# A change to a kernel

A Trainium2 kernel in raw Bass. Each change is traced through the code before it is run; then its result is given, and at the end why.

## The inputs

From the reference program:

~~~python
kernel_name = 'mk_pixart_resid_d4_seqx_r8_c10e00'
~~~

The reference program's inputs, by name, type and shape:

~~~text
x: float32 [64, 64, 128]
ctx_1024: float32 [64, 64, 128]
condB_tau: float32 [64]
fside_BxS2_0: float32 [64, 64]
condB_pt: float32 [64]
_lenS2: int32 [64]
L0_xcond_Wq: float32 [128, 128]
L0_xcond_bq: float32 [128]
L0_xcond_Wk: float32 [128, 128]
L0_xcond_bk: float32 [128]
L0_xcond_Wv: float32 [128, 128]
L0_xcond_bv: float32 [128]
L0_xcond_Wo: float32 [128, 128]
L0_xcond_bo: float32 [128]
L0_ffn_g_info: float32 [12, 2, 128]
L0_ffn_W_qkv: float32 [128, 384]
L0_ffn_W_proj: float32 [128, 128]
L0_ffn_b_proj: float32 [128]
L1_xcond_Wq: float32 [128, 128]
L1_xcond_bq: float32 [128]
L1_xcond_Wk: float32 [128, 128]
L1_xcond_bk: float32 [128]
L1_xcond_Wv: float32 [128, 128]
L1_xcond_bv: float32 [128]
L1_xcond_Wo: float32 [128, 128]
L1_xcond_bo: float32 [128]
L1_ffn_Wg: float32 [128, 8]
L1_ffn_We: float32 [128, 128]
L1_ffn_be: float32 [128]
L2_xcond_W_a: float32 [128, 128]
L2_xcond_W_c: float32 [128, 256]
L2_ffn_gate_w: float32 [128, 8]
L2_ffn_sh_gate: float32 [128, 256]
L2_ffn_sh_up: float32 [128, 256]
L2_ffn_sh_down: float32 [256, 128]
L2_ffn_rt_gate: float32 [8, 128, 256]
L2_ffn_rt_up: float32 [8, 128, 256]
L2_ffn_rt_down: float32 [8, 256, 128]
L3_xcond_Wq: float32 [128, 128]
L3_xcond_bq: float32 [128]
L3_xcond_Wk: float32 [128, 128]
L3_xcond_bk: float32 [128]
L3_xcond_Wv: float32 [128, 128]
L3_xcond_bv: float32 [128]
L3_xcond_Wo: float32 [128, 128]
L3_xcond_bo: float32 [128]
L3_ffn_Wr: float32 [8, 128]
L3_ffn_br: float32 [8]
L3_ffn_W1: float32 [8, 512, 128]
L3_ffn_b1: float32 [8, 512]
L3_ffn_W2: float32 [8, 128, 512]
L3_ffn_b2: float32 [8, 128]
~~~

## The kernel

This version passes the check below. Parts that the changes do not touch are left out, as marked.

~~~python
from contextlib import ExitStack
import numpy as np
import concourse.bass as bass
from concourse import mybir
from concourse.alu_op_type import AluOpType as ALU
ACT = mybir.ActivationFunctionType
AX = mybir.AxisListType
F32 = mybir.dt.float32
BF16 = mybir.dt.bfloat16
I32 = mybir.dt.int32
U32 = mybir.dt.uint32
B, S, D = 64, 64, 128
H, E = 16, 8
G = H // 2
TOK = B * S
TILES = TOK // 128
CHUNK = 512
CHUNKS = TOK // CHUNK
# ... lines 19 to 32 left out
CST = [("ident", 128), ("v_mask", 16), ("add_left", 128), ("head4", HPR), ("heads_pad", 48),
# ... lines 34 to 36 left out
       ("idx_col", 1), ("half_f", 128), ("slot_no", SLOTS), ("row_no", TILES), ("spare_row", SLOTS)]
# ... lines 38 to 42 left out
def constants():
# ... lines 44 to 47 left out
    parts = {
# ... lines 49 to 56 left out
        "not_first": np.tile(np.arange(TILES) > 0, NE)[None, :] + 0 * p[:, None],
# ... lines 58 to 65 left out
        "row_no": 128 * (SLOTS + np.arange(TILES))[None, :] + p[:, None],
# ... lines 67 to 69 left out
def wait_reuse(eng, semaphore, value):
    if not isinstance(value, int) or value > 0:
        eng.wait_ge(semaphore, value)
def pipeline(eng, count, period, lag, step):
    first = -(-max(lag + 1, period) // period)
    for k in range(first * period):
        step(k, k // period, k % period, lambda l, k=k: k - l >= 0)
    with eng.Fori(first, count // period) as turn:
        for u in range(period):
            step(turn * period + u, turn, u, lambda l: True)
    for k in range(count, count + lag):
        step(k, k // period, k % period, lambda l, k=k: k - l < count)
def unrolled(count, lag, step):
    for k in range(count + lag):
        step(k, k // 2, k % 2, lambda l, k=k: 0 <= k - l < count)
def build(nc, a, out):
    ctx = ExitStack()
    with ctx:
# ... lines 88 to 93 left out
        X = sb("X", [128, TILES, D])
        ctxT = sb("ctxT", [128, TOK])
        QT = sb("QT", [128, TILES * (D + 2)])
        ROW = [D + 2, D + 1]
        rows_of_x = [QT[:, 0:TILES * w].rearrange("p (t d) -> p t d", d=w) for w in ROW]
        KT = sb("KT", [128, TOK])
# ... lines 100 to 133 left out
        stats = sb("stats", [128, TILES, 6])
        lnw = sb("lnw", [128, 6, TILES])
        rstd = sb("rstd", [128, TILES])
        nmr = sb("nmr", [128, TILES])
# ... lines 138 to 141 left out
        tau_s = sb("tau_s", [128, B])
# ... lines 143 to 151 left out
        rt = sb("rt", [128, 4, NE, TILES])
# ... lines 153 to 158 left out
        logit = sb("logit", [128, NE, TILES])
        oh = sb("oh", [128, NE, TILES])
# ... lines 161 to 173 left out
        gate = sb("gate", [128, 4, TILES])
# ... lines 175 to 185 left out
        gcols = sb("gcols", [128, 2, TILES])
# ... lines 187 to 189 left out
        e_logit = kbd[0][:, 0:NE * TILES].rearrange("p (e t) -> p e t", e=NE)
        rw = sb("rw", [128, 2, NE])
        rb = sb("rb", [128, NE])
        dest = sb("dest", [128, TILES], U32)
# ... lines 194 to 212 left out
        XS_ROWS = NE * TOK + (SLOTS - TILES) * 128
# ... lines 214 to 238 left out
        stats_ready = sem("stats_ready")
        ln_step = sem("ln_step")
        rsqrt_ready = sem("rsqrt_ready")
        root_inverted = sem("root_inverted")
        norm_ready = sem("norm_ready")
# ... lines 244 to 248 left out
        k_proj = sem("k_proj")
        v_proj = sem("v_proj")
        ctx_first = sem("ctx_first")
        q_ready = sem("q_ready")
        k_ready = sem("k_ready")
# ... lines 254 to 370 left out
        CHAIN_STEPS = 7
# ... lines 372 to 407 left out
        def _(sp):
# ... lines 409 to 430 left out
            for h in range(2):
                sp.dma_start(gcols[64 * h:64 * h + 64, 0, :], a["pt2"][h:h + 1, :].broadcast_to([64, TILES])).then_inc(l2_loaded, 16)
# ... lines 433 to 467 left out
            def mixture(m):
# ... lines 469 to 501 left out
                sp.wait_ge(scattered, 16 * TILES * (m + 1))
# ... lines 503 to 520 left out
            for q in range(4):
                sp.wait_ge(x_updated, TILES * 7 + 8 * q + 8)
# ... lines 523 to 525 left out
        def _(pool):
# ... lines 527 to 532 left out
            for i in range(2):
                rows = slice(64 * i, 64 * i + 64)
# ... lines 535 to 567 left out
            def pause():
                nonlocal pauses
# ... lines 570 to 572 left out
            def scatter(m, q, first, last):
                at, n = GROUP_TILES[m][q]
                ts = slice(at, at + n)
                if first == 0:
# ... lines 577 to 579 left out
                    else:
                        pool.tensor_copy(rows_of_x[1][:, ts, D], row_no[:, ts]).then_inc(numbered, 1)
                        pool.wait_ge(numbered, q + 2)
                for t in range(at + first, at + last):
# ... lines 584 to 587 left out
                    if m == 1 and t == TILES - 3:
# ... lines 589 to 603 left out
            def registers():
                def step(k, turn, u, live):
                    s, r = u, (u + 1) % 2
                    if live(0):
                        wait_reuse(pool, reg_scores, k - 1)
                        pool.tensor_tensor(
                            reg_q[s][:, :].rearrange("p (b i q) -> p b i q", b=4, i=HPR),
                            QT[:, k * 4 * S:(k + 1) * 4 * S].rearrange("p (b s) -> p b s", b=4)[:, :, 0:REG]
                            .unsqueeze(2).broadcast_to([128, 4, HPR, REG]),
                            head4.unsqueeze(1).unsqueeze(3).broadcast_to([128, 4, HPR, REG]),
                            ALU.mult).then_inc(reg_staged, 1)
                    if live(1):
                        c = (k - 1) // 2
                        pool.wait_ge(v_ready, CHUNKS + c + 1)
                        pool.wait_ge(v_upper, CHUNKS + c + 1)
                        wait_reuse(pool, reg_pv, k - 2)
                        pool.tensor_copy(sc2[r][:, :].rearrange("p (g i d) -> p g i d", i=2, d=E),
                                         v_groups[:, 4 * G * (k - 1):4 * G * k, :, 0:E]).then_inc(reg_values, 1)
                unrolled(REG_STEPS, 1, step)
# ... lines 623 to 629 left out
            def mixture(m):
                ln, F, tiles, before = MOE[m]
                if m == 0:
                    pool.wait_ge(x_updated, TILES * 4)
# ... lines 634 to 638 left out
                def put_back(k, turn, u, live):
                    if u % 4 == 0:
                        pool.wait_ge(row_nos, before // 4 + 2 * turn + u // 4 + 1)
# ... lines 642 to 645 left out
                pipeline(pool, tiles, 8, 0, put_back)
# ... lines 647 to 649 left out
            for i in range(2):
                rows = slice(64 * i, 64 * i + 64)
# ... lines 652 to 659 left out
        def _(v):
            v.wait_ge(side_loaded, 48)
            v.tensor_scalar(tau_s[:, :], tau_b[:, :], float(E) ** -0.5, None, ALU.mult).then_inc(ln_step, 1)
            v.tensor_scalar(dl[:, 1, :], dl[:, 0, :], float(E) ** -0.5, None, ALU.mult).then_inc(ln_step, 1)
            v.wait_ge(ln_step, 2)
# ... lines 665 to 675 left out
            n_ln = 2
            def windows():
                v.wait_ge(cst_loaded, CST_DMAS * 16)
                v.wait_ge(l2_loaded, 80)
                v.tensor_scalar(winb[:, 2:3], winb[:, 0:1], -WINDOW, 0.0, ALU.add, ALU.max).then_inc(win_step, 1)
                v.tensor_scalar(winb[:, 3:4], winb[:, 0:1], WINDOW, None, ALU.add).then_inc(win_step, 1)
                v.tensor_copy(winb[:, 1:2], leni[:, :]).then_inc(win_step, 1)
                v.wait_ge(win_step, 3)
                v.tensor_tensor(winb[:, 3:4], winb[:, 3:4], winb[:, 1:2], ALU.min).then_inc(win_step, 1)
                v.tensor_scalar(wmask[:, 0, :], idx_row[0:64, :], winb[:, 2:3], -BIG, ALU.is_lt, ALU.mult).then_inc(win_step, 1)
                v.wait_ge(win_step, 5)
                v.tensor_scalar(wmask[:, 1, :], idx_row[0:64, :], winb[:, 3:4], -BIG, ALU.is_gt, ALU.mult).then_inc(win_step, 1)
                v.wait_ge(win_step, 6)
                v.tensor_tensor(wmaskb[:, :], wmask[:, 0, :], wmask[:, 1, :], ALU.min).then_inc(win_step, 1)
                v.tensor_scalar(gcols[:, 1, :], gcols[:, 0, :], idx_col, None, ALU.subtract).then_inc(gcol_step, 1)
                v.wait_ge(gcol_step, 1)
                v.tensor_tensor(gcols[:, 1, :], gcols[:, 1, :], gcols[:, 1, :], ALU.mult).then_inc(gcol_step, 1)
            def guides():
                v.wait_ge(g_loaded, 16)
                v.tensor_scalar(guide_pad, heads_pad, gcol[:, 0:1], None, ALU.mult).then_inc(sim_step, 1)
                v.tensor_tensor(gcol[:, 1:2], gcol[:, 0:1], gcol[:, 0:1], ALU.mult).then_inc(sim_step, 1)
            def tile_stats(ln, t):
                if ln == 0:
                    v.wait_ge(x_loaded, 64)
                else:
# ... lines 701 to 706 stand in the diff
                n = n_ln
                variance(slice(0, TILES), ln_step, n)
                v.wait_ge(rsqrt_ready, l + 1)
                inverse_root(slice(0, TILES), ln_step, n + 5, root_inverted, l + 1, norm_ready, 2 * l + 1)
                n_ln = n + CHAIN_STEPS
            def variance(ts, counter, n):
                me, mo, se, so = stats[:, ts, 1], stats[:, ts, 4], stats[:, ts, 2], stats[:, ts, 5]
                v.tensor_tensor(lnw[:, 0, ts], me, mo, ALU.add).then_inc(counter, 1)
                v.tensor_tensor(lnw[:, 1, ts], me, mo, ALU.subtract).then_inc(counter, 1)
                v.scalar_tensor_tensor(lnw[:, 2, ts], se, EPS * D, so, ALU.add, ALU.add).then_inc(counter, 1)
                v.wait_ge(counter, n + 2)
                v.scalar_tensor_tensor(lnw[:, 1, ts], lnw[:, 1, ts], 0.25, lnw[:, 1, ts], ALU.mult, ALU.mult).then_inc(counter, 1)
                v.wait_ge(counter, n + 4)
                v.scalar_tensor_tensor(lnw[:, 3, ts], lnw[:, 2, ts], 1.0 / D, lnw[:, 1, ts], ALU.mult, ALU.add).then_inc(counter, 1)
            def inverse_root(ts, counter, n, inverted, i, done, j):
                v.reciprocal(lnw[:, 5, ts], lnw[:, 4, ts]).then_inc(inverted, 1)
                v.wait_ge(inverted, i)
                newton(ts, counter, n, done, j)
            def newton(ts, counter, n, done, j):
                y, t = lnw[:, 5, ts], lnw[:, 1, ts]
                v.tensor_tensor(t, y, y, ALU.mult).then_inc(counter, 1)
                v.wait_ge(counter, n + 1)
                v.scalar_tensor_tensor(t, t, -0.5, lnw[:, 3, ts], ALU.mult, ALU.mult).then_inc(counter, 1)
                v.wait_ge(counter, n + 2)
                v.scalar_tensor_tensor(rstd[:, ts], t, 1.5, y, ALU.add, ALU.mult).then_inc(done, 1)
                v.wait_ge(done, j)
                v.scalar_tensor_tensor(nmr[:, ts], lnw[:, 0, ts], -0.5, rstd[:, ts], ALU.mult, ALU.mult).then_inc(done, 1)
            def normalise_half(ln, k, u):
                if ln not in SHARED_LN:
                    return
                wait_reuse(v, xt_in_psum, CHUNKS * ln + k - 1)
                for j in range(TPC // 2, TPC):
                    t = k * TPC + j
                    v.tensor_scalar(xn[u][:, j, :], X[:, bass.ds(t, 1), :].rearrange("p o d -> p (o d)"),
                                    rstd[:, bass.ds(t, 1)], nmr[:, bass.ds(t, 1)], ALU.mult, ALU.add).then_inc(xn_half, 1)
            def take_values(l, c, slot):
                v.wait_ge(v_proj, CHUNKS * l + c + 1)
                v.tensor_copy(v_groups[0:64, bass.ds(c * CHUNKS * G, CHUNKS * G), 0, 0:E],
                              psO[slot][0:64, :].rearrange("p (g d) -> p g d", d=E)).then_inc(v_ready, 1)
            def keys(l):
                v.wait_ge(cst_loaded, CST_DMAS * 16)
                def step(k, turn, u, live):
                    if live(0):
                        take_values(l, k, u)
                    if l == 0 and live(4):
# ... lines 752 to 761 stand in the diff
                        v.tensor_copy(xts[s][:, :], (psT, psY)[s][:, :]).then_inc(xt_ready, 1)
                    if live(2):
                        c = k - 2
                        r = u
                        v.wait_ge(q_proj, CHUNKS * l + c + 1)
                        v.scalar_tensor_tensor(
                            QT[:, bass.ds(c * CHUNK, CHUNK)].rearrange("p (b s) -> p b s", b=BPC),
                            psS[r][:, :].rearrange("p (b s) -> p b s", b=BPC), bqkv[:, l, 0:1],
                            tau[:, bass.ds(c * BPC, BPC)].unsqueeze(2).broadcast_to([128, BPC, S]),
                            ALU.add, ALU.mult).then_inc(q_ready, 1)
                v.wait_ge(w_loaded, W_DMAS * 16)
                v.wait_ge(norm_ready, 2 * ln + 2)
                pipeline(v, CHUNKS, 2, 2, step)
            def attention(l):
                wb = units_before[l]
                masked = l == 1
                def scores(u):
                    n = wb + u
                    sc = ps_sc[:, :].rearrange("p (r g k) -> p r g k", r=RG, k=S)
                    pr = P_s[u % 2].rearrange("p (t r i k) -> p t r i k", t=2, r=RG, k=S)
                    v.wait_ge(scores_ready, n + 1)
                    for t in range(2):
# ... lines 784 to 790 left out
                    for t in range(2):
                        g = slice(HPR * t, HPR * t + HPR)
# ... lines 793 to 813 left out
                def update(u):
# ... lines 815 to 817 left out
                    v.wait_ge(bo_added, TILES * l + t + 2)
# ... lines 819 to 858 left out
            def four_variances(j):
                v.wait_ge(stats_ready, TILES * 7 + 4 * j + 4)
                variance(slice(4 * j, 4 * j + 4), chain_step, CHAIN_STEPS * j)
            def four_norms(j):
                v.wait_ge(group_root, j + 1)
                newton(slice(4 * j, 4 * j + 4), chain_step, CHAIN_STEPS * j + 5, group_norm, 2 * j + 1)
# ... lines 865 to 870 left out
            def best_of(m, q):
# ... lines 872 to 874 left out
                ts = slice(first, first + size)
                by_tile = lambda x: x.rearrange("p e t -> p t e")
                over = lambda j: gate[:, j, ts].unsqueeze(1).broadcast_to([128, NE, size])
# ... lines 878 to 881 left out
                v.tensor_reduce(gate[:, 0, ts], by_tile(lg), AX.X, ALU.max).then_inc(group_step, 1)
# ... lines 883 to 888 left out
                v.tensor_reduce(gate[:, 1, ts], by_tile(eq), AX.X, ALU.max).then_inc(group_step, 1)
# ... lines 890 to 896 left out
            def place(m, q):
                n = GROUP_STEPS * (GROUPS * m + q)
                first, size = GROUP_TILES[m][q]
                ts = slice(first, first + size)
                v.wait_ge(group_step, n + 6)
                v.tensor_reduce(gate[:, 1, ts], part(m, 5, q).rearrange("p e t -> p t e"), AX.X, ALU.add).then_inc(group_step, 1)
                v.wait_ge(group_step, n + 7)
                v.tensor_copy(dest[:, ts], gate[:, 1, ts]).then_inc(placed, 1)
            def last_groups():
                v.wait_ge(group_norm, 16)
                for t in range(30, TILES):
# ... lines 908 to 914 left out
            def dispatch():
                norms(5)
# ... lines 917 to 922 left out
                v.wait_ge(norm_ready, 2 * 5 + 2)
                rows(0)
                rows(1)
                for k in range(2 * GROUPS + 2):
# ... lines 927 to 931 left out
                    elif q >= 0:
                        rank_of(0, q, psO[1][:, 64:128])
                        v.wait_ge(score_act, q + 1)
                        ts = slice(8 * q, 8 * q + 8)
                        v.tensor_scalar(rows_of_x[0][:, ts, D + 1], gate[:, 2, ts], 0.5, 0.5, ALU.mult, ALU.add).then_inc(scored, 1)
# ... lines 937 to 989 left out
            def registers():
                kept = [xts[i][:, 0:8 * REG_ROWS] for i in range(2)]
                def step(k, turn, u, live):
                    s = u
                    if live(0):
                        sc = psS[s][:, 0:4 * S].rearrange("p (b s) -> p b s", b=4)
                        v.wait_ge(reg_scores, k + 1)
                        wait_reuse(v, reg_shifted, k - 1)
                        v.tensor_reduce(mx[s][:, 0:4], sc, AX.X, ALU.max).then_inc(reg_max, 1)
                        wait_reuse(v, reg_exp, k - 1)
                        v.wait_ge(reg_max, k + 1)
                        v.tensor_tensor(reg_s[s].rearrange("p (b s) -> p b s", b=4), sc,
                                        mx[s][:, 0:4].unsqueeze(2).broadcast_to([128, 4, S]),
                                        ALU.subtract).then_inc(reg_shifted, 1)
                    if live(2):
                        v.wait_ge(reg_pv, k - 1)
                        wait_reuse(v, reg_kept, k - 3)
                        by_head = "p (x i q) -> p x i q"
                        v.tensor_tensor(kept[s].rearrange(by_head, i=HPR, q=REG), psO[s][:, 0:8 * REG_ROWS].rearrange(by_head, i=HPR, q=REG),
                                        head4.unsqueeze(1).unsqueeze(3).broadcast_to([128, 8, HPR, REG]),
                                        ALU.mult).then_inc(reg_masked, 1)
                        v.wait_ge(reg_masked, k - 1)
                        v.tensor_reduce(reg_all[:, k - 2].rearrange("p j (b q) -> p (j b) q", q=REG),
                                        kept[s].rearrange("p (x i q) -> p x q i", i=HPR, q=REG), AX.X, ALU.add).then_inc(reg_kept, 1)
                unrolled(REG_STEPS, 2, step)
            def prepare_own():
                def step(k, turn, u, live):
                    if live(0):
                        v.wait_ge(xt_in_psum, CHUNKS + k + 1)
                        v.tensor_copy(KT[:, bass.ds(k * CHUNK, CHUNK)], (psT, psY)[u][:, :]).then_inc(xt_ready, 1)
                    if live(1):
                        r = (u + 1) % 2
                        v.wait_ge(q_proj, CHUNKS + k)
                        v.tensor_scalar(QT[:, bass.ds((k - 1) * CHUNK, CHUNK)], psS[r][:, :], bqkv[:, 1, 0:1],
                                        float(E) ** -0.5, ALU.add, ALU.mult).then_inc(q_ready, 1)
                pipeline(v, CHUNKS, 2, 1, step)
            keys(0)
# ... lines 1027 to 1030 left out
            norms(0)
            prepare(0, 0, tau_s)
            attention(0)
            norms(1)
# ... lines 1035 to 1038 left out
            norms(2)
            keys(2)
            prepare(2, 2, tau_s)
# ... lines 1042 to 1045 left out
            def routing():
                n = 0
                by_tile = lambda x: x.rearrange("p e t -> p t e")
                best = lambda j: gate[:, j, :].unsqueeze(1).broadcast_to([128, NE, TILES])
# ... lines 1050 to 1054 left out
                v.scalar_tensor_tensor(rt[:, 1, :, :], rt[:, 0, :, :], 0.0, first_w.unsqueeze(2).broadcast_to([128, NE, TILES]),
# ... lines 1056 to 1074 left out
            def mixture1():
                norms(3)
                def step(k, turn, u, live):
                    if live(0):
                        normalise_half(3, k, u)
                    if live(1):
                        xt_evac(3, k - 1, (u + 1) % 2)
                    if live(2):
                        r = u
                        v.wait_ge(route_pe, k - 1)
                        for h, ps in enumerate((psS[r], psO[r])):
                            two = ps[:, 0:2 * (NE + D)].rearrange("p (t c) -> p t c", c=NE + D)
                            v.tensor_copy(logit[:, :, bass.ds((k - 2) * TPC + 2 * h, 2)],
                                          two[:, :, 0:NE].rearrange("p t e -> p e t")).then_inc(logit_half, 1)
                            v.tensor_tensor(Yt[:, bass.ds((k - 2) * CHUNK + 256 * h, 256)].rearrange("p (t d) -> p t d", d=D),
                                            two[:, :, NE:], be[:, :].unsqueeze(1).broadcast_to([128, 2, D]),
                                            ALU.add).then_inc(y_kept, 1)
                v.wait_ge(norm_ready, 2 * 3 + 2)
                pipeline(v, CHUNKS, 2, 2, step)
# ... lines 1094 to 1101 left out
                def update(k, turn, u, live):
# ... lines 1103 to 1109 left out
                pipeline(v, CHUNKS, 2, 1, update)
            def attention2():
                norms(4)
                def step(k, turn, u, live):
# ... lines 1114 to 1137 left out
                v.wait_ge(norm_ready, 2 * 4 + 2)
                pipeline(v, CHUNKS, 2, 5, step)
            mixture1()
            def mixture(m):
# ... lines 1142 to 1147 left out
                def done(ins):
                    nonlocal n
# ... lines 1150 to 1191 left out
                def expert_step(k, turn, u, live):
# ... lines 1193 to 1201 left out
                        v.tensor_copy(w_tile[s][:, 0:cols], wv[:, bass.ds(expert(u % 4) * cols, cols)]).then_inc(e_weights, 1)
                    if m == 1 and live(3):
                        us = (u + 5) % 8
                        v.wait_ge(e_out, before + k - 2)
                        if us % 4 == 0:
                            wait_reuse(v, rows_out[us // 4], 64 * (tiles // 8) + 64 * (turn - (1 if u < 3 else 0)))
                        v.tensor_tensor(ys[us // 4][:, 128 * (us % 4):128 * (us % 4) + 128], psO[(s + 1) % 2][:, 0:128],
                                        b2_all[:, bass.ds(e_back * D, D)], ALU.add).then_inc(e_y, 1)
                    if u % 4 == 3 and live(0):
                        v.wait_ge(e_turned, before + k + 1)
                        wait_reuse(v, rows_out[u // 4], 64 * (tiles // 8) * m + 64 * turn)
                        v.tensor_tensor(to_row[u // 4][:, :], by_row(xl[u // 4], m)[:, :, D], spare_row[:, bass.ds(k - 3, TPC)],
                                        ALU.max).then_inc(row_nos, 1)
                    if live(0):
                        v.wait_ge(e_turned, before + k + 1)
                        wait_reuse(v, e_hidden, before + k - 1)
                        v.tensor_copy(xT[s], (psT, psY)[s][:, 0:128]).then_inc(e_xT, 1)
                    if m == 0 and live(1):
                        r = (s + 1) % 2
                        v.wait_ge(e_act, before + k)
                        wait_reuse(v, e_out, before + k - 2)
                        v.tensor_tensor(hT[r][:, 0:F], act2[r][:, 0:F], psS[r][:, F:2 * F], ALU.mult).then_inc(e_h, 1)
# ... lines 1224 to 1230 stand in the diff
                        xc = X[:, k * TPC:k * TPC + TPC, :].rearrange("p t d -> p (t d)")
                        v.tensor_tensor(xc, QT[:, k * CHUNK:k * CHUNK + CHUNK], xc, ALU.add).then_inc(x_updated, TPC)
# ... lines 1233 to 1242 stand in the diff
        def _(act):
            act.dma_start(W[0][:, :, :], a["W"][0].rearrange("j d e -> d j e")).then_inc(w0_loaded, 16)
            act.dma_start(bqkv[:, :, :].rearrange("p l j -> p (l j)"), a["bqkv"]).then_inc(w0_loaded, 16)
            def rstds(ln):
# ... lines 1247 to 1253 stand in the diff
                    t = k * TPC + j
                    act.activation(xn[u][:, j, :], X[:, bass.ds(t, 1), :].rearrange("p o d -> p (o d)"),
                                   ACT.Identity, bias=nmr[:, bass.ds(t, 1)],
                                   scale=rstd[:, bass.ds(t, 1)]).then_inc(xn_ready, TPC // tiles)
            def take_keys(l, c, slot):
                act.wait_ge(k_proj, CHUNKS * l + c + 1)
                act.activation(KT[:, bass.ds(c * CHUNK, CHUNK)], psP[slot][:, :], ACT.Identity,
                               bias=bqkv[:, l, 1:2]).then_inc(k_ready, 1)
            def take_upper_values(l, c, slot):
                act.wait_ge(v_proj, CHUNKS * l + c + 1)
                act.activation(v_groups[64:128, bass.ds(c * CHUNKS * G, CHUNKS * G), 1, 0:E],
                               psO[slot][64:128, :].rearrange("p (g d) -> p g d", d=E), ACT.Copy).then_inc(v_upper, 1)
            def keys(l):
                def step(k, turn, u, live):
# ... lines 1268 to 1280 stand in the diff
                wb = units_before[l]
                def exponentials(u):
                    for t in range(2):
                        half_p = P_s[u % 2][:, 1024 * t:1024 * t + 1024]
                        act.wait_ge(shifted, 2 * (wb + u) + t + 1)
                        act.activation(half_p, half_p, ACT.Exp).then_inc(exp_ready, 1)
                def take_outputs(u):
                    n = wb + u
                    act.wait_ge(o_turned, n + 1)
                    wait_reuse(act, y_ready, n)
                    act.activation(ots[:, :], psY[:, 256:512], ACT.Copy).then_inc(o_evac, 1)
                def take_pair_and_outputs(p, u):
                    n = wb + u
                    act.wait_ge(o_turned, n + 1)
                    act.wait_ge(pair_turned, p + 1)
                    act.wait_ge(y_ready, n)
                    wait_reuse(act, pair_logits, p - 1)
                    act.activation(pair_and_o[p % 2], psY[:, :], ACT.Copy).then_inc(o_evac, 1)
                def four_roots(j):
                    ts = slice(4 * j, 4 * j + 4)
                    act.wait_ge(chain_step, CHAIN_STEPS * j + 5)
                    act.activation(lnw[:, 4, ts], lnw[:, 3, ts], ACT.Ln).then_inc(group_log, 1)
                    act.wait_ge(group_log, j + 1)
                    act.activation(lnw[:, 5, ts], lnw[:, 4, ts], ACT.Exp, scale=-0.5).then_inc(group_root, 1)
# ... lines 1305 to 1313 left out
                        act.wait_ge(p_turned, 4 * n + c + 1)
                        act.activation(P_t[:, 512 * c:512 * c + 512], ps_pt[:, 512 * (c % 2):512 * (c % 2) + 512],
                                       ACT.Copy).then_inc(p_evac, 1)
                        if l == 3 and c == 2 and u in (3, 5, 7, 9, 11, 13, 15):
                            four_roots((u - 3) // 2)
                if l == 3:
                    act.preload_act_table_set("natural_log_exp_and_others")
                for u in range(UNITS + 2):
                    if l == 3 and u >= PAIR_AT:
                        take_pair_and_outputs(u - PAIR_AT, u - 2)
                    elif u >= 2:
                        take_outputs(u - 2)
                    if 1 <= u <= UNITS:
                        turned(u - 1)
                    if u < UNITS:
                        exponentials(u)
                    if l == 3 and u >= PAIR_AT - 1:
                        normalise_rows(2 * (u - PAIR_AT + 1), 2 * (u - PAIR_AT + 1) + 2)
                if l == 3:
                    four_roots(7)
                    act.wait_ge(pair_turned, PAIRS + 1)
                    act.activation(last_xT[0][:, 0:256], psS[0][:, 0:256], ACT.Copy).then_inc(pair_xT, 1)
                    normalise_rows(28, 30)
# ... lines 1337 to 1347 stand in the diff
                    if live(1):
                        act.wait_ge(reg_turned, k)
                        wait_reuse(act, reg_pv, k - 2)
                        act.activation(Pt[r][:, 0:4 * RG * REG_ROWS].rearrange("p (g q) -> p g q", q=REG_ROWS),
                                       psP[r].rearrange("p (g q) -> p g q", q=32)[:, :, 0:REG_ROWS], ACT.Copy).then_inc(reg_evac, 1)
                    if live(0):
                        act.wait_ge(reg_shifted, k + 1)
                        wait_reuse(act, reg_turned, k - 1)
                        act.activation(reg_p[s].rearrange("p (b j s) -> p b j s", b=4, j=2),
                                       reg_s[s].rearrange("p (b s) -> p b s", b=4).unsqueeze(2).broadcast_to([128, 4, 2, S]),
                                       ACT.Exp).then_inc(reg_exp, 1)
                unrolled(REG_STEPS, 1, step)
                act.wait_ge(reg_pv, REG_STEPS)
            act.wait_ge(w0_loaded, 32)
            keys(0)
            rstds(0)
            prepare(0)
            attention(0)
            act.wait_ge(gcol_step, 2)
            act.activation(gcols[:, 1, :], gcols[:, 1, :], ACT.Exp, scale=-1.0 / DEV_POW).then_inc(gauss_ready, 1)
            rstds(1)
            prepare(1)
# ... lines 1370 to 1372 left out
            rstds(2)
            keys(2)
            prepare(2)
# ... lines 1376 to 1382 left out
            def mixture1():
                for c in range(4):
                    take_a(c)
                rstds(3)
                def step(k, turn, u, live):
                    normalise(3, k, u)
                pipeline(act, CHUNKS, 2, 0, step)
# ... lines 1390 to 1405 left out
            def attention2():
                rstds(4)
                act.wait_ge(gauss_ready, 1)
                def step(k, turn, u, live):
                    s, r = u, (u + 1) % 2
                    if live(4):
                        act.wait_ge(c_in_psum, k - 3)
                        wait_reuse(act, x_updated, TILES * 4 + TPC * (k - 5))
                        act.activation(th[s][:, :], psC[s][:, :], ACT.Tanh).then_inc(th_ready, 1)
                    if live(0):
                        normalise(4, k, u)
                    if live(3):
                        act.wait_ge(at_turned, k - 2)
                        wait_reuse(act, c_in_psum, k - 4)
                        for t in range(TPC):
                            act.activation(at2[r][:, 128 * t:128 * t + 128], psO[1][:, 128 * t:128 * t + 128], ACT.Copy,
                                           scale=gcols[:, 1, bass.ds((k - 3) * TPC + t, 1)]).then_inc(at_ready, 1)
                    if live(2):
                        act.wait_ge(nmx_ready, k - 1)
                        wait_reuse(act, at_turned, k - 3)
                        wait_reuse(act, rd2_ready, k - 3)
                        for t in range(TPC):
                            act.activation(sc2[s][:, 128 * t:128 * t + 128], psW[s][:, 128 * t:128 * t + 128], ACT.Exp,
                                           bias=nmx[s][:, t:t + 1], accum_out=den[s][:, 0, t:t + 1]).then_inc(e2_ready, 1)
                pipeline(act, CHUNKS, 2, 4, step)
            mixture1()
            def mixture(m):
# ... lines 1433 to 1442 left out
                if m == 0:
                    rstds(ln)
                    act.preload_act_table_set("silu_and_others")
# ... lines 1446 to 1460 left out
                def swish_step(k, turn, u, live):
                    s = u % 2
                    if live(0):
                        if u % 4 == 0:
                            act.wait_ge(tiles_loaded[u // 4], 64 * (turn + 1))
# ... lines 1466 to 1468 left out
                        act.wait_ge(e_hidden, k - 1)
                        wait_reuse(act, e_h, k - 3)
                        act.activation(act2[s][:, 0:F], psS[s][:, 0:F], ACT.Silu).then_inc(e_act, 1)
                    if live(3):
                        act.wait_ge(e_out, k - 2)
                        us = (u + 5) % 8
                        if us % 4 == 0:
                            wait_reuse(act, rows_out[us // 4], 64 * (turn - (1 if u < 3 else 0)))
                        act.activation(ys[us // 4][:, 128 * (us % 4):128 * (us % 4) + 128], psO[(s + 1) % 2][:, 0:128],
                                       ACT.Copy).then_inc(e_y, 1)
                def relu_step(k, turn, u, live):
                    s = u % 2
                    act.wait_ge(e_hidden, before + k + 1)
                    wait_reuse(act, e_out, before + k - 1)
                    for j in range(F // 128):
                        cols = slice(128 * j, 128 * j + 128)
                        done = act.activation(hT[s][:, cols], psS[s][:, cols], ACT.Relu, bias=w_tile[s][:, 512 + j:513 + j])
                    done.then_inc(e_h, 1)
                if m == 0:
                    act.wait_ge(sh_out, CHUNKS)
                    pipeline(act, tiles, 8, 3, swish_step)
                else:
# ... lines 1491 to 1499 stand in the diff
        def _(pe):
            pe.wait_ge(w0_loaded, 32)
            as_bf16 = cst[:, 0:256].bitcast(BF16)
            def keep_clock(bank, n):
                for _ in range(n):
                    pe.matmul(bank, as_bf16[:, 0:128], as_bf16, start=True, stop=True)
            def normalised(ln, k):
                pe.wait_ge(xn_ready, TPC * (CHUNKS * ln + k + 1))
                if ln in SHARED_LN:
                    pe.wait_ge(xn_half, TPC // 2 * (CHUNKS * SHARED_LN.index(ln) + k + 1))
            def project_kv(l, c, src, slot):
                w = W[l]
                wait_reuse(pe, k_ready, CHUNKS * l + c - 1)
                pe.matmul(psP[slot][:, :], w[:, 1, :], src, start=True, stop=True).then_inc(k_proj, 1)
                wait_reuse(pe, v_ready, CHUNKS * l + c - 1)
                wait_reuse(pe, v_upper, CHUNKS * l + c - 1)
                for b in range(BPC):
                    for i in range(2):
                        mm = pe.matmul(psO[slot][64 * i:64 * i + 64, 64 * b:64 * b + 64], src[:, S * b:S * b + S],
                                       w[:, 2, 64 * i:64 * i + 64], start=True, stop=True)
                mm.then_inc(v_proj, 1)
            def keys(l):
                def step(k, turn, u, live):
                    if l == 0:
                        pe.wait_ge(ctx_first if k < 2 else ctx_loaded, 16 if k < 2 else 48)
                    project_kv(l, k, ctxT[:, k * CHUNK:k * CHUNK + CHUNK], u)
                unrolled(CHUNKS, 0, step)
            def prepare(l, ln, kept=None):
                w = W[l]
                def step(k, turn, u, live):
                    s = u % 2
                    if live(0):
                        normalised(ln, k)
                        wait_reuse(pe, xt_ready, CHUNKS * ln + k - 1)
                        for j in range(TPC):
                            mm = pe.transpose((psT, psY)[s][:, 128 * j:128 * j + 128], xn[u][:, j, :], ident)
                        mm.then_inc(xt_in_psum, 1)
                    if live(1):
                        c = k - 1
                        r = (s + 1) % 2
                        pe.wait_ge(xt_ready, CHUNKS * ln + k)
                        wait_reuse(pe, q_ready, CHUNKS * l + k - 2)
                        x_t = xts[r][:, :] if kept is None else kept[:, bass.ds(c * CHUNK, CHUNK)]
                        pe.matmul(psS[r][:, :], w[:, 0, :], x_t, start=True, stop=True).then_inc(q_proj, 1)
                pipeline(pe, CHUNKS, 2, 1, step)
            def attention(l):
# ... lines 1546 to 1555 left out
                def scores(u):
# ... lines 1557 to 1559 left out
                    for r in range(RG):
                        rows = slice(32 * r, 32 * r + (3 if masked else 6))
# ... lines 1562 to 1571 left out
                    for t in range(2):
                        for b in range(2):
                            at = (UNIT * u + 2 * t + b) * S
                            for r in range(RG):
                                rows = slice(32 * r, 32 * r + 32)
# ... lines 1577 to 1580 left out
                def turn(u, c):
# ... lines 1582 to 1604 left out
                def turn_outputs(u):
                    n = wb + u
                    pe.wait_ge(ots_ready, n + 1)
                    wait_reuse(pe, x_updated, TILES * UPD_OF[l] + 2 * u if u else 0)
# ... lines 1609 to 1635 left out
                for u in range(UNITS + 2):
# ... lines 1637 to 1650 left out
                    if 1 <= u <= UNITS:
                        turn(u - 1, 0)
                        turn(u - 1, 1)
                        values(u - 1, 0)
                        turn(u - 1, 2)
# ... lines 1656 to 1661 left out
                    if 1 <= u <= UNITS:
                        values(u - 1, 1)
                        turn(u - 1, 3)
# ... lines 1665 to 1747 left out
            def mixture1():
                pe.wait_ge(w1f_loaded, 48)
                def step(k, turn, u, live):
                    if live(0):
                        turn_x(3, k, u)
                    if live(1):
                        r = (u + 1) % 2
                        pe.wait_ge(xt_ready, CHUNKS * 3 + k)
                        wait_reuse(pe, y_kept, 2 * (k - 2))
                        for j in range(TPC):
                            mm = pe.matmul((psS[r], psO[r])[j // 2][:, (NE + D) * (j % 2):(NE + D) * (j % 2 + 1)],
                                           xts[r][:, 128 * j:128 * j + 128], w1f[:, :], start=True, stop=True)
                        mm.then_inc(route_pe, 1)
                pipeline(pe, CHUNKS, 2, 1, step)
# ... lines 1762 to 1768 left out
            def attention2():
# ... lines 1770 to 1772 left out
                def step(k, turn, u, live):
# ... lines 1774 to 1803 left out
                pipeline(pe, CHUNKS, 2, 2, step)
            def mixture(m):
# ... lines 1806 to 1876 left out
                def expert_step(k, turn, u, live):
                    s = u % 2
                    if live(0):
                        if m == 0:
                            pe.wait_ge(e_scaled, k + 1)
                        elif u % 4 == 0:
                            pe.wait_ge(tiles_loaded[u // 4], 64 * (tiles // 8) * m + 64 * (turn + 1))
# ... lines 1884 to 1904 left out
                pipeline(pe, tiles, 8, 2, expert_step)
# ... lines 1906 to 1928 left out
            def registers():
# ... lines 1930 to 1934 left out
                def step(k, turn, u, live):
                    s, r = u, (u + 1) % 2
                    if live(0):
# ... lines 1938 to 1940 left out
                        for b in range(4):
                            at = k * 4 * S + S * b
                            for g in range(RG):
                                rows = slice(32 * g, 32 * g + 32)
# ... lines 1945 to 1974 left out
                unrolled(REG_STEPS, 2, step)
            keys(0)
# ... lines 1977 to 1984 left out
            prepare(0, 0)
            pe.wait_ge(rows_moved, 16 * DELTA_ROWS)
            attention(0)
            prepare(1, 1, KT)
# ... lines 1989 to 1991 left out
            keys(2)
            prepare(2, 2)
# ... lines 1994 to 1998 left out
            keys(3)
            prepare(3, 6)
# ... lines 2001 to 2004 left out
def kernel(**inputs):
# ... lines 2006 to 2027 left out
    arrays["pt2"] = np.ascontiguousarray(i["condB_pt"].reshape(TILES, 2).T)
    arrays["condB_pt"] = np.ascontiguousarray(i["condB_pt"].reshape(TILES, 2).T).reshape(B, 1)
    arrays["lenS2"] = np.ascontiguousarray(i["_lenS2"].reshape(TILES, 2).T).reshape(B, 1)
# ... lines 2031 to 2045 left out
~~~

## The check

Each version is built for the chip and then run in the instruction-level simulator with its race detector on. The run must end, and the outputs must be finite and agree with the reference within bounds. A version can fail by a data race, a semaphore race, a deadlock, NaN or inf, wrong values, a read of memory that it has not written, or a refusal by the build. The simulator fills memory that was never written with NaN and refuses most reads of bytes that still belong to an earlier tile. The race detector takes semaphore waits and drains, with what follows from them, as order. Queue order serves between TensorE's matmuls and transposes, except in the row-tile case below; on another engine it does not order a compute instruction's write after an earlier compute instruction's read, whatever the distance. It also counts as data races, when nothing orders them, two engines on one PSUM bank and 32-partition quadrant, reads included; two matmuls from different row tiles of one tiling mode into one bank and quadrant; and two Pool instructions in which different Q7 cores both read or both write the same 16 partitions, the cores being counted from each operand's start partition. A wait on an engine's compute instruction covers its earlier compute instructions. Most reads of SBUF or PSUM bytes last written under another tensor's name are refused, padding included.

## Change 1, to the kernel above

~~~diff
--- before.py
+++ after.py
@@ -701,6 +701,16 @@
                     v.wait_ge(x_updated, TILES * (ln - 1) + t + 1)
                 v.bn_stats(stats[:, bass.ds(t, 1), :].rearrange("p o c -> p (o c)"),
                            X[:, bass.ds(t, 1), :].rearrange("p o d -> p (o d)")).then_inc(stats_ready, 1)
+            def norms_of(ts, i):
+                nonlocal n_ln
+                n = n_ln
+                v.wait_ge(stats_ready, TILES * 6 + ts.stop)
+                variance(ts, ln_step, n)
+                n_ln = n + CHAIN_STEPS
+                def finish():
+                    v.wait_ge(rsqrt_ready, 7 + i)
+                    inverse_root(ts, ln_step, n + 5, root_inverted, 7 + i, norm_ready, 2 * (6 + i) + 1)
+                return finish
             def norms(l):
                 nonlocal n_ln
                 v.wait_ge(stats_ready, TILES * (l + 1))
@@ -752,10 +762,12 @@
                         for t in range(TPC):
                             tile_stats(0, (k - 4) * TPC + t)
                 pipeline(v, CHUNKS, 2, 4 if l == 0 else 0, step)
-            def prepare(l, ln, tau):
+            def prepare(l, ln, tau, between=None):
                 def step(k, turn, u, live):
                     if live(0):
                         normalise_half(ln, k, u)
+                        if between and isinstance(k, int) and k == 0:
+                            between()
                     if live(1):
                         s = (u + 1) % 2
                         v.wait_ge(xt_in_psum, CHUNKS * ln + k)
@@ -1224,7 +1236,6 @@
                 pipeline(v, tiles, 8, 1 if m == 0 else 3, expert_step)
                 if m == 0:
                     v.wait_ge(sh_added, CHUNKS)
-                    keys(3)
                 for q in range(4):
                     v.wait_ge(rows_back[q], 16 * (m + 1))
                     for k in range(2 * q, 2 * q + 2):
@@ -1233,10 +1244,16 @@
                     if m == 0:
                         for t in range(8 * q, 8 * q + 8):
                             tile_stats(6, t)
+                        if q == 1:
+                            finish_first = norms_of(slice(0, TILES // 2), 0)
+                        if q == 2:
+                            finish_first()
+            def second_norms():
+                norms_of(slice(TILES // 2, TILES), 1)()
+                v.wait_ge(norm_ready, 2 * 7 + 2)
             attention2()
             mixture(0)
-            norms(6)
-            prepare(3, 6, tau_s)
+            prepare(3, 6, tau_s, second_norms)
             attention(3)
             mixture(1)
         @block.scalar
@@ -1247,7 +1264,12 @@
                 act.wait_ge(ln_step, 2 + CHAIN_STEPS * ln + 5)
                 act.activation(lnw[:, 4, :], lnw[:, 3, :], ACT.Sqrt).then_inc(rsqrt_ready, 1)
                 act.wait_ge(norm_ready, 2 * ln + 2)
+            def root_of(ts, i):
+                act.wait_ge(ln_step, 2 + CHAIN_STEPS * (6 + i) + 5)
+                act.activation(lnw[:, 4, ts], lnw[:, 3, ts], ACT.Sqrt).then_inc(rsqrt_ready, 1)
             def normalise(ln, k, u):
+                if ln == 6 and isinstance(k, int) and k == 1:
+                    act.wait_ge(norm_ready, 2 * 7 + 2)
                 wait_reuse(act, xt_in_psum, CHUNKS * ln + k - 1)
                 tiles = TPC // 2 if ln in SHARED_LN else TPC
                 for j in range(tiles):
@@ -1268,13 +1290,18 @@
                     take_keys(l, k, u)
                     take_upper_values(l, k, u)
                 pipeline(act, CHUNKS, 2, 0, step)
-            def prepare(ln):
-                pipeline(act, CHUNKS, 2, 0, lambda k, turn, u, live: normalise(ln, k, u))
-            def take_own(c):
+            def prepare(ln, between=None):
+                def step(k, turn, u, live):
+                    normalise(ln, k, u)
+                    if between and isinstance(k, int) and k == 0:
+                        between()
+                pipeline(act, CHUNKS, 2, 0, step)
+            def take_all(l, c):
                 slot = c % 2
-                act.wait_ge(v_proj, CHUNKS + c + 1)
-                take_keys(1, c, slot)
-                take_upper_values(1, c, slot)
+                if l == 1:
+                    act.wait_ge(v_proj, CHUNKS * l + c + 1)
+                take_keys(l, c, slot)
+                take_upper_values(l, c, slot)
                 act.activation(v_groups[0:64, c * CHUNKS * G:c * CHUNKS * G + CHUNKS * G, 0, 0:E],
                                psO[slot][0:64, :].rearrange("p (g d) -> p g d", d=E), ACT.Copy).then_inc(v_ready, 1)
             def attention(l):
@@ -1337,11 +1364,11 @@
                     act.wait_ge(pair_turned, PAIRS + 2)
                     act.activation(last_xT[1], psS[1][:, :], ACT.Copy).then_inc(pair_xT, 1)
             def classes():
-                take_own(0)
+                take_all(1, 0)
                 act.wait_ge(sim_act, 1)
                 act.activation(n2[1][:, :], n2[0][:, :], ACT.Sqrt).then_inc(sim_act, 1)
                 for c in range(1, CHUNKS):
-                    take_own(c)
+                    take_all(1, c)
             def registers():
                 def step(k, turn, u, live):
                     s, r = u, (u + 1) % 2
@@ -1491,9 +1518,13 @@
                     pipeline(act, tiles, 8, 0, relu_step)
             attention2()
             mixture(0)
-            keys(3)
-            rstds(6)
-            prepare(6)
+            act.preload_act_table_set("sqrt_and_others")
+            for c in range(CHUNKS):
+                take_all(3, c)
+                if c == 5:
+                    root_of(slice(0, TILES // 2), 0)
+            act.wait_ge(norm_ready, 2 * 6 + 2)
+            prepare(6, lambda: root_of(slice(TILES // 2, TILES), 1))
             attention(3)
             mixture(1)
         @block.tensor
~~~

### Trace

1. Hunks in order.
   - Vector gains `norms_of(ts, i)`: `stats`, `lnw`, `rstd`, `nmr`, `ln_step`, `root_inverted`, `norm_ready`, `rsqrt_ready`.
   - Vector `prepare` gains `between`, called at k = 0.
   - Vector's `keys(3)` is removed from mixture(0).
   - The statistics loop calls `norms_of(slice(0, 16), 0)` at q = 1 and its `finish` at q = 2. `second_norms` replaces the rest of `norms(6)`.
   - Scalar gains `root_of` and a `norm_ready` wait at ln 6, k = 1.
   - Scalar `prepare` gains `between`. `take_own` becomes `take_all(l, c)`, touching psP, psO, KT, `v_groups`, `k_ready`, `v_upper`, `v_ready`.
   - `classes` is renamed accordingly.
   - Scalar's tail preloads the sqrt set, runs eight static `take_all(3, c)` with the first `root_of` after c = 5, then the rest of the split norm.

2. Do the `ln_step` numbers still agree? `n_ln` starts at 2 and each norm adds 7 (five in `variance`, two in `newton`). After norms 0 to 5 it is 44. First half: `variance` waits 46 and 48 and ends at 49. Scalar waits `2 + 7*6 + 5` = 49. `newton` gets n+5 = 49 and waits 50, 51. Second half: n = 51, waits 53 and 55, ends at 56; scalar waits 2 + 49 + 5 = 56. `newton` waits 57, 58. All agree.

3. `rsqrt_ready`: six earlier increments, then 7 and 8, against waits 7 + i. `root_inverted` reaches 7, 8. `norm_ready`: 12 before, then 13, 14 and 15, 16; `newton` waits 2*(6+i)+1 = 13 and 15. Vector's `prepare` waits 2*6+2 = 14, met by the first half. `four_variances` and `newton` of the last norm use `chain_step`, `group_norm` and `group_root`, so they do not consume these counts.

4. Statistics: `stats_ready` has 192 from six norms. TILES = 32. At q = 1, `tile_stats` has covered t = 0..15, so the wait 192 + 16 is reachable. At the second half 192 + 32 is reachable after q = 3. `finish_first` is bound at q = 1 before its call at q = 2, both under `m == 0`.

5. Does the early norm overwrite anything still being read? The row `lnw[:, 0]` was last read by the `nmr` instruction of norm 5, and Vector waits `norm_ready` 12 in dispatch. Scalar's read of `lnw[:, 3]` is covered by `rsqrt_ready` 6. Scalar's write to `lnw[:, 4]` follows Vector's reciprocal read because `rstds(5)` waited `norm_ready` 12. The two halves use columns 0:16 and 16:32, so the later statistics, the second variance and the second root never touch first-half bytes.

6. Can scalar use incomplete norms? Scalar waits 14, then `normalise(6, 0, 0)` reads tiles from 0..3, whose `rstd` and `nmr` are final. X tiles 0..3 were updated at q = 0, and Vector's statistics waits put those updates before `norm_ready` 14. Meanwhile Vector may update X tiles 24..31 at q = 3: other bytes. At k = 1 scalar waits 16, so the symbolic trips and k = 4..7 see all of the second half. Vector's own k = 1 follows `second_norms`, which waits 16.

7. Is `k` really an int at 0 and 1? Scalar: lag 0, period 2, first = ceil(max(1,2)/2) = 1, so k = 0, 1 are static. Vector: lag 2, first = ceil(max(3,2)/2) = 2, so k = 0..3 are static. The extra Vector trips k = 8 and 9 do not meet `k == 0`. Both hooks fire exactly once.

8. Deadlock trial. Vector at q = 2 waits for `rsqrt_ready` 7. Scalar gives it after `take_all(3, 5)`, which needs `k_proj` 30 and `v_proj` 30. PE gives those after reuse waits on `k_ready`, `v_upper` and `v_ready`, now all raised by scalar. Formerly Vector ran all of `keys(3)` before updating X, so PE's key step cannot depend on that update. Next, scalar waits 14, supplied by `finish_first`; scalar normalises chunk 0, needing only `xt_in_psum` 47, then issues the second root on `ln_step` 56. Vector reaches 56 after its k = 0 half and waits 8. Scalar's k = 1 wait for 16 comes after its root. No cycle.

9. `take_all(3, c)` without the leading `v_proj` wait: is psO read too early? `take_keys` waits `k_proj` 24+c+1 and reads psP only; `take_upper_values` waits `v_proj` 24+c+1 before either psO read. The lower copy follows on the same engine with that wait held. For c = 2 PE waits `k_ready`, `v_ready` and `v_upper` at 25, and the `v_ready` increment sits on the last psO read of c = 0. Only scalar reads these banks now, so the old pair of readers in one bank is gone.

10. Lower `v_groups` bytes now come from scalar, formerly from Vector. Earlier PE reads precede `v_proj` 25, since a wait on an engine's compute instruction covers its earlier compute instructions. Vector's write in keys(2) comes before PE's `v_ready` wait at 24 in c = 1 at the latest; for c = 0 the bytes of that chunk were counted at 17, below the wait of 23. Could scalar's 25th count race Vector's 24th? PE's attention(2) waits are left out, but it must have the values of layer 2 before it uses them. The same change of incrementing engine occurs between layers 0 and 1.

11. Removed waits on Vector: `cst_loaded`, already held, and `v_proj` 25..32, which told Vector that PE had left the experts. What follows is `rows_back[q]`, a DMA that needs expert rows out, hence `e_y` and `e_out`. `sh_added` stays. In `prepare`, the first xts write waits `xt_in_psum` 49. PE's progress is therefore still known before buffers are reused. Whether `xn` or `v_groups` shares storage with mixture buffers is in left-out lines; the upper `v_groups` half and KT were already written by scalar at this point.

12. Operand legality: the lower copy is the form used for l = 1, PSUM partitions 0:64 to SBUF. Table sets: the Trainium skill's page on ScalarE activation LUTs says cheap functions such as copy and identity are in every set, so `sqrt_and_others` serves `take_all`, the roots and `normalise`. Attention(3) then preloads its own set.

13. After `second_norms`, attention(3) rewrites `lnw`: Vector holds `norm_ready` 16, covering both halves' reads. No count has shifted.

14. No fault is found. The riskiest new access is scalar's chunk-0 read of X, `rstd` and `nmr` while Vector still works on later tiles; `act.wait_ge(norm_ready, 2 * 6 + 2)` together with the disjoint halves closes it, and the k = 1 wait for 16 closes the rest. The remaining doubt lies in hidden aliasing and hidden waits. The forecast is a pass.

Verdict before the run: it passes the check (chance of passing: 84 in 100).

### Result

The version passed the check.

## Why change 1 passed

A near version failed with a data race:

~~~text
RaceCondition: Single-core race (core 0)
WRITE(KT) without proper synchronization with prior op READ(KT) which is PE instruction #1430, but this WRITE is only synchronized with PE instructions through #1428.
Prior Instruction I-10499 :  PE Matmult out=[dt.float32@ps_pt_set+65536:[[1024, 64], [1, 64]]] in=[dt.float32@W1_set+320:[[512, 128], [1, 64]], dt.float32@KT_set:[[4096, 128], [1, 64]]] start_tensor_calc=True stop_tensor_calc=True tile_size=(128, 64) tile_position=(0, 64) 
[cut]
~~~

From that version to this one:

~~~diff
--- before.py
+++ after.py
@@ -1251,4 +1251,5 @@
             def second_norms():
                 norms_of(slice(TILES // 2, TILES), 1)()
+                v.wait_ge(norm_ready, 2 * 7 + 2)
             attention2()
             mixture(0)
@@ -1298,4 +1299,6 @@
             def take_all(l, c):
                 slot = c % 2
+                if l == 1:
+                    act.wait_ge(v_proj, CHUNKS * l + c + 1)
                 take_keys(l, c, slot)
                 take_upper_values(l, c, slot)
~~~

Layer 1 is the fragile case in `take_all`. There KT is both source and destination: `prepare_own` stores the transposed input in it, and `take_keys` overwrites each chunk with the keys. In `project_kv` the key matmul increments `k_proj`. The value matmuls then read the same `src`, and only the last of them increments `v_proj`. `take_keys` itself waits only for `k_proj`.

The near version had no wait ahead of `take_keys`. Its message shows a KT write ordered with PE only through #1428, while #1430 still reads KT. That reader takes `W1_set+320`, which is `w[:, 2, 64:128]`, at column tile 64: a value matmul, with #1428 likely the key matmul. The rule, from the message, is that this write needs a wait covering every earlier reader of the KT chunk it overwrites.

`if l == 1:` with `act.wait_ge(v_proj, CHUNKS * l + c + 1)` restores that order. The original `take_own` had the same wait. Layer 3 can go without it because PE's `keys(l)` passes `ctxT`, and `k_proj` covers PE's earlier KT reads.

The other differing line, `v.wait_ge(norm_ready, 2 * 7 + 2)`, covers the last `nmr` write before Vector's later `normalise_half`. No printed message shows its absence alone: not run.

On a chip. No chip run of this version is shown, and a pass in the simulator leaves that open.

The trace in hindsight. The pass was forecast. Steps 8 and 9 decided most of it: the counts 30, 25 and 47 recount correctly, and for layer 3 psP and psO are each read after the matching wait. Step 9 examined the missing leading `v_proj` wait only for psO. It did not ask why layer 1 keeps it, so the in-place KT overwrite, the risk shown by the near run, was left unclosed. Steps 6 and 13 did rely on the other restored line, the wait for 16. 

Steps 10 and 11 rested partly on left-out lines: PE's attention waits, the row DMAs and possible shared storage. The pass settles those for the simulator's check only.

To carry over. When one evacuation helper is made to serve several layers and a wait becomes conditional, check for each layer whether its destination is also a matmul source, and whether the remaining wait covers the last matmul that reads it.
